# A change to a kernel

A Trainium2 kernel in Tile for eight cores. Each change is traced through the code before it is run; then its result is given, and at the end why.

## The inputs

From the reference program:

~~~python
kernel_name = 'mk_early_fusion_d1_tok_img1024_r4_9833e4'
~~~

The reference program's inputs, by name, type and shape, before any split over the cores:

~~~text
x: bfloat16 [32, 3, 96, 96]
txt: bfloat16 [32, 32, 256]
L0_tok_W: bfloat16 [768, 256]
L0_tok_b: bfloat16 [256]
L0_tok_cls_token: bfloat16 [1, 1, 256]
L0_tok_pos_embedding: bfloat16 [1, 37, 256]
L0_tok_gamma: bfloat16 [256]
L0_tok_beta: bfloat16 [256]
L0_attn_Wq: bfloat16 [256, 1024]
L0_attn_Wk: bfloat16 [256, 1024]
L0_attn_Wv: bfloat16 [256, 1024]
L0_attn_Wo: bfloat16 [1024, 256]
L0_attn_rel_bias_table: bfloat16 [32, 16]
L0_ffn_gate_w: bfloat16 [256, 8]
L0_ffn_Wu: bfloat16 [8, 256, 64]
L0_ffn_Wv: bfloat16 [8, 256, 64]
L0_ffn_Wo: bfloat16 [8, 64, 256]
~~~

## The kernel

This version passes the check below.

~~~python
import math
import ml_dtypes
import numpy as np
import concourse.bass as bass
import concourse.tile as tile
from concourse import mybir
from concourse.replica_groups import get_cc_xor_peer_info
BF = mybir.dt.bfloat16
FH = mybir.dt.float16
F32 = mybir.dt.float32
ACT = mybir.ActivationFunctionType
ALU = mybir.AluOpType
AX = mybir.AxisListType
NB = 4
SI = 37
ST = 32
S = SI + ST
E = 256
H = 16
def input_shard_spec():
    cores = ("core_a", "core_b", "hbm")
    return {"x": (cores, None, None, None), "txt": (cores, None, None)}
def _bucket_onehot():
    rel = np.arange(-(S - 1), S)
    nb, max_exact, max_distance = 16, 8, 128
    out = (rel > 0).astype(np.int32) * nb
    rp = np.abs(rel)
    safe = np.maximum(rp, 1).astype(np.float32)
    large = max_exact + (
        np.log(safe / np.float32(max_exact)).astype(np.float32)
        / np.float32(math.log(max_distance / max_exact))
        * np.float32(nb - max_exact)
    ).astype(np.int32)
    large = np.minimum(large, nb - 1)
    bucket = out + np.where(rp < max_exact, rp, large)
    return (np.arange(32)[:, None] == bucket[None, :]).astype(np.float32)
C_ID = 0
C_TOK = 128
C_IOTA = C_TOK + 2 * SI
CA_W = C_IOTA + 8
C_HOT = 0
C_ANTI = 2 * S
CH_W = C_ANTI + S
def _constants():
    a = np.zeros((128, CA_W), np.float32)
    a[:, C_ID : C_ID + 128] = np.eye(128)
    for b in range(2):
        o = C_TOK + b * SI
        for i in range(SI):
            a[i, o + i] = 1.0
        a[SI, o] = 1.0
        a[SI + 1, o + 1 : o + SI] = 1.0
    a[:, C_IOTA : C_IOTA + 8] = np.arange(8)
    c = np.zeros((S, CH_W), np.float32)
    c[:32, C_HOT : C_HOT + 2 * S - 1] = _bucket_onehot()[:, ::-1]
    for i in range(S):
        c[S - 1 - i, C_ANTI + i] = 1.0
    e = np.zeros((8, 512), np.float32)
    for k in range(8):
        e[k, k * 64 : (k + 1) * 64] = 0.5
    return [m.astype(ml_dtypes.bfloat16) for m in (a, c, e)]
def kernel(tc, ins, outs):
    nc = tc.nc
    out = outs[0]
    x, txt = ins["x"], ins["txt"]
    cadram, chdram, cedram = [
        nc.inline_tensor(m, name=f"kconst{i}") for i, m in enumerate(_constants())
    ]
    ddram = nc.dram_tensor("relbias", [H, 2 * S], BF)
    import contextlib
    ET = mybir.EngineType
    NP = 4
    with contextlib.ExitStack() as es:
        sb = es.enter_context(tc.sbuf_pool(name="sb", bufs=1))
        wk = es.enter_context(tc.sbuf_pool(name="wk", bufs=4))
        pp = es.enter_context(tc.psum_pool(name="pp", bufs=1))
        es.enter_context(
            tc.manual_schedule(engines={ET.PE, ET.Activation, ET.DVE, ET.SP, ET.Pool})
        )
        N0 = 2 * SI
        TN = [N0, N0, 128]
        C0 = [0, N0, 2 * N0]
        order = (2, 0, 1)
        def big(dtype=F32):
            shape = [128, 2, 512] if dtype == F32 else [128, 2, 1024]
            return pp.tile(shape, dtype, name="big", tag="big", bufs=2)
        def one(tag, dtype=F32):
            shape = [128, 512] if dtype == F32 else [128, 1024]
            return pp.tile(shape, dtype, name=tag, tag=tag, bufs=1)
        def accum():
            return pp.tile([128, 2, 512], F32, name="acc", tag="acc", bufs=1)
        nc.scalar.preload_act_table_set("natural_log_exp_and_others")
        XS = sb.tile([72, 1536], BF, name="XS")
        nc.sync.dma_start(
            out=XS[:], in_=x[:, :, :, :].rearrange("b c (h i) w -> (b c h) (i w)", h=6)
        )
        HT_ = sb.tile([128, E], BF, name="HT_")
        nc.scalar.dma_start(out=HT_[:], in_=txt[:, :, :].rearrange("b s e -> (b s) e"))
        def wload(name, src, k, eng=None):
            t = sb.tile([128, k, src.shape[-1]], BF, name=name)
            (eng or nc.sync).dma_start(out=t[:], in_=src.rearrange("(k p) e -> p k e", p=128))
            return t
        CA = sb.tile([128, CA_W], BF, name="CA")
        nc.sync.dma_start(out=CA[:], in_=cadram[:, :])
        TW = wload("TW", ins["L0_tok_W"][:, :], 6, nc.scalar)
        ADD = sb.tile([SI + 2, E], BF, name="ADD")
        nc.sync.dma_start(out=ADD[0:SI, :], in_=ins["L0_tok_pos_embedding"][0, :, :])
        CH = sb.tile([S, CH_W], BF, name="CH")
        nc.scalar.dma_start(out=CH[:], in_=chdram[:, :])
        nc.sync.dma_start(out=ADD[SI : SI + 1, :], in_=ins["L0_tok_cls_token"][0, :, :])
        nc.sync.dma_start(out=ADD[SI + 1 : SI + 2, :], in_=ins["L0_tok_b"][:].unsqueeze(0))
        TAB = sb.tile([32, H], BF, name="TAB")
        nc.sync.dma_start(out=TAB[:], in_=ins["L0_attn_rel_bias_table"][:, :])
        WQ = wload("WQ", ins["L0_attn_Wq"][:, :], 2)
        WK = wload("WK", ins["L0_attn_Wk"][:, :], 2)
        PTs = [[sb.tile([128, NB, SI], BF, name=f"PT{ih}{c}") for c in range(3)] for ih in range(2)]
        for ih in range(2):
            for c in range(3):
                nc.gpsimd.memset(PTs[ih][c][:, :, 0:1], 0.0)
        GAM = sb.tile([2 * SI, E], BF, name="GAM")
        nc.gpsimd.dma_start(out=GAM[:], in_=ins["L0_tok_gamma"][:].unsqueeze(0).to_broadcast([2 * SI, E]))
        BET = sb.tile([2 * SI, E], BF, name="BET")
        nc.gpsimd.dma_start(out=BET[:], in_=ins["L0_tok_beta"][:].unsqueeze(0).to_broadcast([2 * SI, E]))
        CE = sb.tile([8, 512], BF, name="CE")
        nc.gpsimd.dma_start(out=CE[:], in_=cedram[:, :])
        ident = CA[:, C_ID : C_ID + 128]
        ZW = sb.tile([128, 512], BF, name="ZW")
        nc.vector.memset(ZW[:], 0.0)
        def warm(n, dst, cols=512):
            for _ in range(n):
                nc.tensor.matmul(dst[:, 0:cols], lhsT=ZW[:, 0:128], rhs=ZW[:, 0:cols], start=True, stop=True)
        warm(6, one("pc"))
        EPS = sb.tile([128, 1], F32, name="EPS")
        nc.vector.memset(EPS[:], 1e-5)
        ONES = sb.tile([128, 64], BF, name="ONES")
        nc.vector.memset(ONES[:], 1.0)
        ONS = sb.tile([S, S], BF, name="ONS")
        nc.gpsimd.memset(ONS[:], 1.0)
        BT = sb.tile([S, H, S], BF, name="BT")
        EB = sb.tile([S, H, S], BF, name="EB")
        PB = sb.tile([128, NP, 2, NB * S], BF, name="PB")
        V = sb.tile([128, NB, 1024], FH, name="V")
        nc.gpsimd.memset(V[64:128], 0.0)
        nc.gpsimd.memset(PB[64:128], 0.0)
        EV = [sb.tile([TN[t], 8, E], BF, name=f"EV{t}") for t in range(3)]
        V8 = sb.tile([128, 3, 8], F32, name="V8")
        nc.gpsimd.memset(V8[:], 0.0)
        I8 = sb.tile([128, 3, 8], mybir.dt.uint32, name="I8")
        nc.gpsimd.memset(I8[:], 0)
        for t in range(3):
            nc.gpsimd.memset(EV[t][:], 0.0)
        cc = es.enter_context(
            tc.collective(replica_groups=[list(range(8))], shared_outs=[EV[t][:] for t in range(3)], sems=3)
        )
        XR = []
        for ih in range(2):
            xr = sb.tile([72, 6, 8, 16], BF, name=f"XR{ih}")
            src = XS[:].rearrange("p (i w j) -> p w i j", i=16, w=6)[:, :, ih * 8 : ih * 8 + 8, :]
            nc.vector.tensor_copy(out=xr[:], in_=src)
            XR.append(xr)
        pts = [big(BF), big(BF)]
        for ih in range(2):
            for wp in range(6):
                nc.tensor.transpose(
                    pts[ih][:, 0, wp * 72 : (wp + 1) * 72], XR[ih][:, wp].rearrange("p i j -> p (i j)"),
                    ident[0:72, 0:72],
                )
        def patch_evac(ih, c, eng):
            dst = PTs[ih][c][:, :, 1:SI].rearrange("p b (h w) -> p b h w", h=6)
            src = pts[ih][:, 0, 0:432].rearrange("p (w b c h) -> p c b h w", w=6, c=3, b=NB)[:, c]
            if eng == 0:
                nc.vector.tensor_copy(out=dst, in_=src)
            else:
                nc.scalar.copy(dst, src)
        def rstd(dst, var):
            nc.scalar.activation(dst, var, ACT.Ln, bias=EPS[0 : dst.shape[0], :])
            nc.scalar.activation(dst, dst, ACT.Exp, scale=-0.5)
        def bn(src, n):
            st = wk.tile([128, 6], F32, name="st")
            nc.vector.bn_stats(out=st[0:n, :], in_=src)
            return st
        def aggr(st, n):
            mv = wk.tile([128, 2], F32, name="mv")
            nc.vector.bn_aggr(out=mv[0:n, :], in_=st[0:n, :])
            rs = wk.tile([128, 1], F32, name="rs")
            rstd(rs[0:n, :], mv[0:n, 1:2])
            return mv, rs
        def normed(src, n, mv, rs):
            hn = wk.tile([128, E], FH, name="hn")
            nc.vector.tensor_scalar(
                out=hn[0:n, :], in0=src, scalar1=mv[0:n, 0:1], scalar2=rs[0:n, :], op0=ALU.subtract, op1=ALU.mult
            )
            return hn
        stT = bn(HT_[:], 128)
        I16 = sb.tile([128, 128], FH, name="I16")
        nc.vector.tensor_copy(out=I16[:], in_=ident)
        ident16 = I16[:]
        lnT = aggr(stT, 128)
        hnT = normed(HT_[:], 128, *lnT)
        for c in range(3):
            patch_evac(0, c, 0)
            patch_evac(1, c, 1)
        ph = []
        def embed(t):
            p = one("pc") if t == 0 else accum()[:, 0, :]
            ph.append(p[0:N0, 0:E])
            nc.tensor.matmul(
                ph[t], lhsT=CA[0 : SI + 2, C_TOK : C_TOK + N0], rhs=ADD[:, :], start=True, stop=False
            )
            for i, (c, ih) in enumerate([(0, 0), (0, 1), (1, 0), (1, 1), (2, 0), (2, 1)]):
                nc.tensor.matmul(
                    ph[t], lhsT=PTs[ih][c][:].rearrange("p b t -> p (b t)")[:, N0 * t : N0 * (t + 1)],
                    rhs=TW[:, 2 * c + ih, :], start=False, stop=(i == 5),
                )
        warm(3, one("pd"))
        pb = one("pc")
        nc.tensor.matmul(
            pb[0:H, 0 : 2 * S], lhsT=TAB[:, :], rhs=CH[0:32, C_HOT : C_HOT + 2 * S], start=True, stop=True
        )
        DB = sb.tile([H, 2 * S], BF, name="DB")
        nc.scalar.activation(DB[:], pb[0:H, 0 : 2 * S], ACT.Exp)
        nc.sync.dma_start(out=ddram[:, :], in_=DB[:])
        WV = wload("WV", ins["L0_attn_Wv"][:, :], 2)
        src = ddram[:, 0:S]
        nc.sync.dma_start(out=BT[:], in_=bass.AP(src.tensor, src.offset, [[1, S], [2 * S, H], [1, S]]))
        WO = wload("WO", ins["L0_attn_Wo"][:, :], 8)
        GW = wload("GW", ins["L0_ffn_gate_w"][:, :], 2)
        FU = sb.tile([128, 2, 512], BF, name="FU")
        FV = sb.tile([128, 2, 512], BF, name="FV")
        for W, nm in ((FU, "L0_ffn_Wu"), (FV, "L0_ffn_Wv")):
            for k in range(2):
                nc.sync.dma_start(
                    out=W[:, k, :].rearrange("p (e r) -> p e r", e=8),
                    in_=ins[nm][:, k * 128 : (k + 1) * 128, :].rearrange("e p r -> p e r"),
                )
        FO = wload("FO", ins["L0_ffn_Wo"][:, :, :].rearrange("e r d -> (e r) d"), 4)
        HNI = sb.tile([128, 2, NB * SI], FH, name="HNI")
        HNT = sb.tile([128, 2, 128], FH, name="HNT")
        ptT = one("pd", FH)
        for k in range(2):
            nc.tensor.transpose(ptT[:, k * 128 : (k + 1) * 128], hnT[:, k * 128 : (k + 1) * 128], ident16)
        nc.scalar.copy(HNT[:].rearrange("p k s -> p (k s)"), ptT[:, 0:256])
        embed(0)
        embed(1)
        QT = sb.tile([128, 8, NB * S], FH, name="QT")
        KT = sb.tile([128, 8, NB * S], FH, name="KT")
        def seq_cols(dst, j0, nj, s0, s1):
            return dst[:, j0 : j0 + nj, :].rearrange("p j (b s) -> p j b s", b=NB)[:, :, :, s0:s1]
        def qk_text(W):
            p = big()
            for j in range(8):
                for k in range(2):
                    nc.tensor.matmul(
                        p[:, j // 4, (j % 4) * 128 : (j % 4 + 1) * 128],
                        lhsT=W[:, k, j * 128 : (j + 1) * 128], rhs=HNT[:, k, :],
                        start=(k == 0), stop=(k == 1), skip_group_check=True,
                    )
            return p
        def qk_text_evac(p, dst, half):
            src = p[:, half, :].rearrange("p (j b s) -> p j b s", j=4, b=NB)
            nc.scalar.copy(seq_cols(dst, 4 * half, 4, SI, S), src)
        VP = [sb.tile([128, 1024], FH, name=f"VP{t}") for t in range(3)]
        def project_v(t, p):
            n = TN[t]
            for g in range(2):
                for k in range(2):
                    lhs = HNT[:, k, :] if t == 2 else HNI[:, k, N0 * t : N0 * (t + 1)]
                    nc.tensor.matmul(
                        p[0:n, g, :], lhsT=lhs, rhs=WV[:, k, g * 512 : (g + 1) * 512],
                        start=(k == 0), stop=(k == 1),
                    )
            return p
        def evac_v(p, t, eng):
            n = TN[t]
            src, dst = p[0:n].rearrange("p g c -> p (g c)"), VP[t][0:n, :]
            if eng == 0:
                nc.vector.tensor_copy(out=dst, in_=src)
            else:
                nc.scalar.copy(dst, src)
            for bb in range(4 if t == 2 else 2):
                if t == 2:
                    nc.sync.dma_start(out=V[SI:S, bb, :], in_=VP[t][32 * bb : 32 * bb + 32, :])
                else:
                    nc.sync.dma_start(out=V[0:SI, 2 * t + bb, :], in_=VP[t][SI * bb : SI * bb + SI, :])
        pq = qk_text(WQ)
        pk = qk_text(WK)
        HI = sb.tile([N0, 2, E], FH, name="HI")
        hi = [HI[:, t, :] for t in range(2)]
        xh = [None, None]
        def ln1_a(t, ln):
            xh[t] = wk.tile([N0, E], F32, name="xh")
            nc.vector.scalar_tensor_tensor(
                out=xh[t][:], in0=ph[t], scalar=ln[0][0:N0, 0:1], in1=GAM[:], op0=ALU.subtract, op1=ALU.mult
            )
        def ln1_b(t, ln):
            nc.vector.scalar_tensor_tensor(
                out=hi[t], in0=xh[t][:], scalar=ln[1][0:N0, :], in1=BET[:], op0=ALU.mult, op1=ALU.add
            )
        pti = [None, None]
        hns = [None, None]
        def hn_transpose(t):
            pti[t] = one("pd" if t == 0 else "pc", FH)
            for k in range(2):
                nc.tensor.transpose(
                    pti[t][:, k * N0 : (k + 1) * N0], hns[t][0:N0, k * 128 : (k + 1) * 128], ident16[0:N0, 0:N0]
                )
            nc.vector.tensor_copy(
                out=HNI[:, :, C0[t] : C0[t] + N0], in_=pti[t][:, 0 : 2 * N0].rearrange("p (k s) -> p k s", k=2)
            )
        ln10 = aggr(bn(ph[0], N0), N0)
        ln1_a(0, ln10)
        st1 = bn(ph[1], N0)
        qk_text_evac(pq, QT, 0)
        ln1_b(0, ln10)
        ln11 = aggr(st1, N0)
        st0 = bn(hi[0], N0)
        qk_text_evac(pq, QT, 1)
        ln1_a(1, ln11)
        ln20 = aggr(st0, N0)
        ln1_b(1, ln11)
        qk_text_evac(pk, KT, 0)
        st1 = bn(hi[1], N0)
        ln21 = aggr(st1, N0)
        hns[0] = normed(hi[0], N0, *ln20)
        pvT = project_v(2, accum())
        hn_transpose(0)
        hns[1] = normed(hi[1], N0, *ln21)
        pv0 = project_v(0, big())
        hn_transpose(1)
        qk_text_evac(pk, KT, 1)
        evac_v(pvT, 2, 1)
        evac_v(pv0, 0, 1)
        def qk_image(j0, nj, p):
            for i, W in enumerate((WQ, WK)):
                for j in range(nj):
                    for k in range(2):
                        nc.tensor.matmul(
                            p[:, i, j * 148 : (j + 1) * 148],
                            lhsT=W[:, k, (j0 + j) * 128 : (j0 + j + 1) * 128], rhs=HNI[:, k, :],
                            start=(k == 0), stop=(k == 1), skip_group_check=True,
                        )
            return p
        def qk_image_evac(p, j0, nj, first):
            for i, dst in enumerate((QT, KT)):
                src = p[:, i, 0 : nj * 148].rearrange("p (j b s) -> p j b s", j=nj, b=NB)
                if i == 0 and first:
                    nc.scalar.copy(seq_cols(dst, j0, nj, 0, SI), src)
                else:
                    nc.vector.tensor_copy(out=seq_cols(dst, j0, nj, 0, SI), in_=src)
        CT = sb.tile([128, 8, NB * S], FH, name="CT")
        CK = sb.tile([16, NB * S], F32, name="CK")
        STs, PRs, PDs, PCs, LDs, RDs = {}, {}, {}, {}, {}, {}
        def scores(j):
            st = big()
            STs[j] = st
            for b in range(NB):
                for p in range(2):
                    nc.tensor.matmul(
                        st[0:S, p, b * S : (b + 1) * S],
                        lhsT=KT[64 * p : 64 * p + 64, j, b * S : (b + 1) * S],
                        rhs=QT[64 * p : 64 * p + 64, j, b * S : (b + 1) * S],
                        start=True, stop=True, skip_group_check=True,
                    )
        def probs(j):
            PR = wk.tile([S, 2, NB, S], BF, name="PR")
            nc.scalar.activation(
                PR[:].rearrange("k p b q -> k p (b q)"), STs[j][0:S, :, 0 : NB * S], ACT.Exp, scale=0.125
            )
            PRs[j] = PR
        def biased(j):
            nc.vector.tensor_mul(
                out=PB[0:S, j % NP].rearrange("k p (b q) -> k p b q", b=NB), in0=PRs[j][:],
                in1=EB[:, 2 * j : 2 * j + 2, :].unsqueeze(2).to_broadcast([S, 2, NB, S]),
            )
        def denom(j):
            PDs[j] = one("pd")
            for p in range(2):
                nc.tensor.matmul(
                    PDs[j][64 * p : 64 * p + 64, 0 : NB * S], lhsT=ONES[:, :], rhs=PB[:, j % NP, p, :],
                    start=True, stop=True,
                )
        def context(j):
            PCs[j] = one("pc")
            for b in range(NB):
                for p in range(2):
                    h = 2 * j + p
                    nc.tensor.matmul(
                        PCs[j][64 * p : 64 * p + 64, b * S : (b + 1) * S],
                        lhsT=V[:, b, h * 64 : (h + 1) * 64], rhs=PB[:, j % NP, p, b * S : (b + 1) * S],
                        start=True, stop=True, skip_group_check=True,
                    )
        def logden(j, check=True):
            LDs[j] = wk.tile([128, NB * S], F32, name="ld")
            nc.scalar.activation(LDs[j][:], PDs[j][:, 0 : NB * S], ACT.Ln)
            if check:
                nc.sync.dma_start(out=CK[2 * j : 2 * j + 2, :], in_=LDs[j][0:128:64, :])
        def inverse(j):
            RDs[j] = wk.tile([128, NB * S], F32, name="rd")
            nc.scalar.activation(RDs[j][:], LDs[j][:], ACT.Exp, scale=-1.0)
        def divide(j):
            pc = PCs[j][:, 0 : NB * S].rearrange("p (b s) -> p b s", b=NB)
            rv = RDs[j][:].rearrange("p (b s) -> p b s", b=NB)
            nc.vector.tensor_mul(
                out=CT[:, j, 0:148].rearrange("p (b s) -> p b s", b=NB), in0=pc[:, :, 0:SI], in1=rv[:, :, 0:SI]
            )
            nc.vector.tensor_mul(
                out=CT[:, j, 148:276].rearrange("p (b s) -> p b s", b=NB), in0=pc[:, :, SI:S], in1=rv[:, :, SI:S]
            )
        def views(acc):
            return [acc[0:N0, 0, 0:E], acc[0:N0, 0, E : 2 * E], acc[:, 1, 0:E]]
        def residual(acc):
            nc.tensor.matmul(
                acc[0:N0, 0, :], lhsT=ident[0:N0, 0:N0], rhs=HI[:].rearrange("p t e -> p (t e)"),
                start=True, stop=False, skip_group_check=True,
            )
            nc.tensor.matmul(acc[:, 1, 0:E], lhsT=ident, rhs=HT_[:], start=True, stop=False, skip_group_check=True)
        def out_proj(j, H2):
            for t in range(3):
                n = TN[t]
                nc.tensor.matmul(
                    H2[t], lhsT=CT[:, j, C0[t] : C0[t] + n], rhs=WO[:, j, :], start=False, stop=(j == 7),
                    skip_group_check=True,
                )
        def expand_bias(i):
            h0, nh = ((0, 7), (7, 7), (14, 2))[i]
            pe = one("pd" if i % 2 == 0 else "pc")
            nc.tensor.matmul(
                pe[0:S, 0 : nh * S], lhsT=CH[:, C_ANTI : C_ANTI + S],
                rhs=BT[:, h0 : h0 + nh, :].rearrange("p h q -> p (h q)"), start=True, stop=True,
            )
            nc.vector.tensor_copy(
                out=EB[:, h0 : h0 + nh, :].rearrange("p h q -> p (h q)"), in_=pe[0:S, 0 : nh * S]
            )
        expand_bias(0)
        p0 = qk_image(0, 3, big())
        qk_image_evac(p0, 0, 3, True)
        expand_bias(1)
        expand_bias(2)
        pv1 = project_v(1, accum())
        evac_v(pv1, 1, 1)
        p1 = qk_image(3, 3, big())
        scores(0)
        probs(0)
        qk_image_evac(p1, 3, 3, False)
        biased(0)
        scores(1)
        probs(1)
        p2 = qk_image(6, 2, accum())
        denom(0)
        logden(0)
        qk_image_evac(p2, 6, 2, False)
        biased(1)
        scores(2)
        inverse(0)
        probs(2)
        acc = accum()
        H2 = views(acc)
        residual(acc)
        scores(3)
        biased(2)
        for j in range(8):
            context(j)
            divide(j)
            if j + 1 < 8:
                denom(j + 1)
                logden(j + 1)
            if j + 3 < 8:
                probs(j + 3)
                biased(j + 3)
            if j + 1 < 8:
                inverse(j + 1)
            if j + 4 < 8:
                scores(j + 4)
            if j >= 1:
                out_proj(j - 1, H2)
        out_proj(7, H2)
        HM = sb.tile([128, 2, NB * S], FH, name="HM")
        SG = sb.tile([128, 4, NB * S], FH, name="SG")
        GT = sb.tile([8, NB * S], FH, name="GT")
        DV = sb.tile([128, 3], F32, name="DV")
        th = sb.tile([128, 3], F32, name="th")
        EQ = sb.tile([128, 3, 2, 8], F32, name="EQ")
        WT = sb.tile([128, 3, 2], F32, name="WT")
        EW = sb.tile([128, 3, 2, 8], FH, name="EW")
        O = [sb.tile([TN[t], E], BF, name=f"O{t}") for t in range(3)]
        OK = sb.tile([32, 2], BF, name="OK")
        MX = sb.tile([32, 2], F32, name="MX")
        NOK = sb.tile([1, 1], mybir.dt.int32, name="NOK")
        def safe_rows():
            nc.vector.tensor_reduce(
                out=MX[0:16, 0:1], in_=CK[:], axis=AX.X, op=ALU.max, apply_absolute_value=True
            )
            nc.vector.tensor_reduce(
                out=MX[:, 1:2], in_=TAB[:], axis=AX.X, op=ALU.max, apply_absolute_value=True
            )
            nc.vector.tensor_single_scalar(out=OK[0:16, 0:1], in_=MX[0:16, 0:1], scalar=40.0, op=ALU.is_le)
            nc.vector.tensor_single_scalar(out=OK[:, 1:2], in_=MX[:, 1:2], scalar=23.0, op=ALU.is_le)
        def safe_count():
            pn = one("pc")
            nc.tensor.matmul(pn[0:1, 0:1], lhsT=OK[0:16, 0:1], rhs=ONES[0:16, 0:1], start=True, stop=False)
            nc.tensor.matmul(pn[0:1, 0:1], lhsT=OK[:, 1:2], rhs=ONES[0:32, 0:1], start=False, stop=True)
            nc.vector.tensor_copy(out=NOK[:], in_=pn[0:1, 0:1])
        def finish(H2, O, check):
            pw = big()
            warm(8, pw[:, 0, :])
            pt3 = big(FH)
            ln3, hn3 = {}, {}
            st3 = {2: bn(H2[2], 128), 0: bn(H2[0], N0)}
            def aggr_only(t):
                n = TN[t]
                mv = wk.tile([128, 2], F32, name="mv")
                nc.vector.bn_aggr(out=mv[0:n, :], in_=st3[t][0:n, :])
                ln3[t] = (mv, wk.tile([128, 1], F32, name="rs"))
            def ln_half(t, i):
                n = TN[t]
                mv, rs = ln3[t]
                if i == 0:
                    nc.scalar.activation(rs[0:n, :], mv[0:n, 1:2], ACT.Ln, bias=EPS[0:n, :])
                else:
                    nc.scalar.activation(rs[0:n, :], rs[0:n, :], ACT.Exp, scale=-0.5)
            aggr_only(2)
            st3[1] = bn(H2[1], N0)
            aggr_only(0)
            aggr_only(1)
            ln_half(2, 0)
            ln_half(0, 0)
            ln_half(2, 1)
            ln_half(1, 0)
            ln_half(0, 1)
            ln_half(1, 1)
            hn3[2] = normed(H2[2], 128, *ln3[2])
            nm = wk.tile([128, 1], F32, name="nm")
            nc.vector.scalar_tensor_tensor(
                out=nm[0:N0, :], in0=ln3[1][0][0:N0, 0:1], scalar=-1.0, in1=ln3[1][1][0:N0, :],
                op0=ALU.mult, op1=ALU.mult,
            )
            hn3[0] = normed(H2[0], N0, *ln3[0])
            hn3[1] = wk.tile([128, E], FH, name="hn")
            nc.scalar.activation(
                hn3[1][0:N0, :], H2[1], ACT.Identity, scale=ln3[1][1][0:N0, :], bias=nm[0:N0, :]
            )
            nc.scalar.preload_act_table_set("silu_and_others")
            for t in order:
                n = TN[t]
                for k in range(2):
                    nc.tensor.transpose(
                        pt3[:, 0, k * 276 + C0[t] : k * 276 + C0[t] + n], hn3[t][0:n, k * 128 : (k + 1) * 128],
                        ident16[0:n, 0:n],
                    )
                if t != 1:
                    warm(2 if t == 2 else 1, pw[:, 0, :])
                dst = HM[:, :, C0[t] : C0[t] + n]
                src = pt3[:, 0, 0:552].rearrange("p (k s) -> p k s", k=2)[:, :, C0[t] : C0[t] + n]
                nc.vector.tensor_copy(out=dst, in_=src)
            pg = one("pd")
            LG = [pg[0 : TN[t], t * 8 : t * 8 + 8] for t in range(3)]
            for t in order:
                n = TN[t]
                for k in range(2):
                    nc.tensor.matmul(
                        LG[t], lhsT=HM[:, k, C0[t] : C0[t] + n], rhs=GW[:, k, :],
                        start=(k == 0), stop=(k == 1), skip_group_check=True,
                    )
            PUV, SU, SV = {}, {}, {}
            def expert(c):
                p = big()
                PUV[c] = p
                for i, W in enumerate((FU, FV)):
                    for k in range(2):
                        nc.tensor.matmul(
                            p[:, i, 0 : NB * S], lhsT=W[:, k, 128 * c : 128 * (c + 1)], rhs=HM[:, k, :],
                            start=(k == 0), stop=(k == 1),
                        )
            def act_u(c):
                SU[c] = wk.tile([128, NB * S], FH, name="su")
                nc.scalar.activation(SU[c][:], PUV[c][:, 0, 0 : NB * S], ACT.Silu)
            def mul_v(c):
                SV[c] = wk.tile([128, NB * S], FH, name="sv")
                nc.vector.tensor_mul(out=SV[c][:], in0=PUV[c][:, 1, 0 : NB * S], in1=SU[c][:])
            expert(0)
            expert(1)
            for t in order:
                nc.vector.max(out=V8[0 : TN[t], t, :], in_=LG[t])
            nc.vector.tensor_sub(out=DV[:], in0=V8[:, :, 0], in1=V8[:, :, 1])
            for t in order:
                nc.vector.max_index(out=I8[0 : TN[t], t, :], in_max=V8[0 : TN[t], t, :], in_values=LG[t])
            nc.scalar.activation(th[:], DV[:], ACT.Tanh, scale=0.5)
            act_u(0)
            nc.vector.tensor_tensor(
                out=EQ[:], in0=CA[:, C_IOTA : C_IOTA + 8].unsqueeze(1).unsqueeze(1).to_broadcast([128, 3, 2, 8]),
                in1=I8[:, :, 0:2].unsqueeze(3).to_broadcast([128, 3, 2, 8]), op=ALU.is_equal,
            )
            nc.vector.tensor_scalar_add(out=WT[:, :, 0], in0=th[:], scalar1=1.0)
            nc.vector.tensor_scalar(
                out=WT[:, :, 1], in0=th[:], scalar1=-1.0, scalar2=1.0, op0=ALU.mult, op1=ALU.add
            )
            nc.vector.tensor_mul(out=EW[:], in0=EQ[:], in1=WT[:].unsqueeze(3).to_broadcast([128, 3, 2, 8]))
            pgt = one("pc")
            for t in order:
                n = TN[t]
                for i in range(2):
                    nc.tensor.matmul(
                        pgt[0:8, C0[t] : C0[t] + n], lhsT=EW[0:n, t, i, :], rhs=ident[0:n, 0:n],
                        start=(i == 0), stop=(i == 1), skip_group_check=True,
                    )
            nc.scalar.copy(GT[:], pgt[0:8, 0:276])
            act_u(1)
            mul_v(0)
            if check:
                safe_rows()
            mul_v(1)
            def gate(c):
                p = one("pd" if c % 2 == 0 else "pc")
                nc.tensor.matmul(
                    p[:, 0 : NB * S], lhsT=CE[:, c * 128 : (c + 1) * 128], rhs=GT[:], start=True, stop=True
                )
                if c % 2 == 0:
                    nc.vector.tensor_mul(out=SG[:, c, :], in0=p[:, 0 : NB * S], in1=SV[c][:])
                else:
                    gx = wk.tile([128, NB * S], FH, name="gx")
                    nc.scalar.copy(gx[:], p[:, 0 : NB * S])
                    nc.vector.tensor_mul(out=SG[:, c, :], in0=gx[:], in1=SV[c][:])
            def ffn_out(c):
                for t in order:
                    n = TN[t]
                    nc.tensor.matmul(
                        H2[t], lhsT=SG[:, c, C0[t] : C0[t] + n], rhs=FO[:, c, :], start=False, stop=(c == 3),
                        skip_group_check=True,
                    )
            gate(0)
            expert(2)
            act_u(2)
            mul_v(2)
            gate(1)
            expert(3)
            act_u(3)
            mul_v(3)
            ffn_out(0)
            gate(2)
            ffn_out(1)
            gate(3)
            ffn_out(2)
            if check:
                safe_count()
            ffn_out(3)
            nc.vector.tensor_copy(out=O[2][:], in_=H2[2])
            nc.scalar.copy(O[0][:], H2[0])
            nc.vector.tensor_copy(out=O[1][:], in_=H2[1])
        finish(H2, O, True)
        nok = nc.values_load(NOK[0:1, 0:1], min_val=0, max_val=48)
        with tc.If(nok < 48):
            pb = one("pc")
            nc.tensor.matmul(
                pb[0:H, 0 : 2 * S], lhsT=TAB[:, :], rhs=CH[0:32, C_HOT : C_HOT + 2 * S], start=True, stop=True
            )
            nc.vector.tensor_scalar_mul(out=DB[:], in0=pb[0:H, 0 : 2 * S], scalar1=8.0)
            nc.sync.dma_start(out=ddram[:, :], in_=DB[:])
            src = ddram[:, 0:S]
            nc.sync.dma_start(out=BT[:], in_=bass.AP(src.tensor, src.offset, [[1, S], [2 * S, H], [1, S]]))
            SC = sb.tile([S, 2, NB, S], BF, name="SC")
            NM = sb.tile([S, 2 * NB], BF, name="NM")
            DG = sb.tile([S, 2, NB, S], BF, name="DG")
            acc2 = accum()
            residual(acc2)
            for j in range(8):
                st = big()
                STs[j] = st
                for p in range(2):
                    nc.tensor.matmul(
                        st[0:S, p, 0 : NB * S], lhsT=CH[:, C_ANTI : C_ANTI + S],
                        rhs=BT[:, 2 * j + p, :].unsqueeze(1).to_broadcast([S, NB, S]),
                        start=True, stop=False, skip_group_check=True,
                    )
                for b in range(NB):
                    for p in range(2):
                        nc.tensor.matmul(
                            st[0:S, p, b * S : (b + 1) * S],
                            lhsT=KT[64 * p : 64 * p + 64, j, b * S : (b + 1) * S],
                            rhs=QT[64 * p : 64 * p + 64, j, b * S : (b + 1) * S],
                            start=False, stop=False, skip_group_check=True,
                        )
                nc.vector.tensor_copy(out=SC[:].rearrange("k p b q -> k p (b q)"), in_=st[0:S, :, 0 : NB * S])
                pm = one("pd", BF)
                for i in range(2 * NB):
                    nc.tensor.transpose(pm[0:S, 70 * i : 70 * i + S], SC[:, i // NB, i % NB, :], ident[0:S, 0:S])
                nc.vector.tensor_reduce(
                    out=NM[:], in_=pm[0:S, 0 : 140 * NB].rearrange("q (i k) -> q i k", k=70)[:, :, 0:S],
                    axis=AX.X, op=ALU.max, negate=True,
                )
                nc.vector.tensor_mul(
                    out=DG[:].rearrange("k p b q -> k (p b) q"),
                    in0=ident[0:S, 0:S].unsqueeze(1).to_broadcast([S, 2 * NB, S]),
                    in1=NM[:].unsqueeze(2).to_broadcast([S, 2 * NB, S]),
                )
                for p in range(2):
                    nc.tensor.matmul(
                        st[0:S, p, 0 : NB * S], lhsT=ONS[:], rhs=DG[:, p].rearrange("k b q -> k (b q)"),
                        start=False, stop=True, skip_group_check=True,
                    )
                nc.scalar.activation(PB[0:S, j % NP], st[0:S, :, 0 : NB * S], ACT.Exp, scale=0.125)
                denom(j)
                context(j)
                logden(j, False)
                inverse(j)
                divide(j)
                out_proj(j, views(acc2))
            OF = [sb.tile([TN[t], E], BF, name=f"OF{t}") for t in range(3)]
            finish(views(acc2), OF, False)
            for t in order:
                nc.gpsimd.tensor_copy(out=O[t][:], in_=OF[t][:])
        for arm in tc.SwitchCoreId([ET.Pool], n=256):
            r = arm.logical % 8
            peer = get_cc_xor_peer_info(arm.logical, r, node_id_4=arm.node_id_4)
            for t in order:
                cc.remote_dma(
                    EV[t][:, r, :], O[t][:], remote_sem=cc.sems[t], pid=peer.peer_pid,
                    routing_id=peer.peer_routing_id, dma_engine_mask=peer.peer_dma_mask,
                )
            if r == 0:
                inc = sum(
                    bin(get_cc_xor_peer_info(arm.logical ^ q, q, node_id_4=arm.node_id_4).peer_dma_mask).count("1")
                    for q in range(8)
                )
                for t in order:
                    cc.wait_inc(cc.sems[t], inc, acquire=[EV[t][:]])
        ov = out[:, :, :].rearrange("(r b) s e -> b s r e", b=NB)
        for t in order:
            nb, n, s0 = (NB, ST, SI) if t == 2 else (2, SI, 0)
            for b in range(nb):
                eng = nc.scalar if b % 2 else nc.sync
                eng.dma_start(
                    out=ov[b if t == 2 else 2 * t + b, s0 : s0 + n], in_=EV[t][n * b : n * b + n]
                )
~~~

## The check

Each version is built for the chip and then run in the instruction-level simulator with its race detector on. The run must end, and the outputs must be finite and agree with the reference within bounds. A version can fail by a data race, a semaphore race, a deadlock, NaN or inf, wrong values, a read of memory that it has not written, or a refusal by the build. The simulator fills memory that was never written with NaN and refuses most reads of bytes that still belong to an earlier tile. Tile gives a tile its slot at its first write; tiles of one tag take their slots in the order in which the code first writes them, while other ready work may be reordered; a deadlock over slots is found when the kernel is built.

## Change 1, to the kernel above

~~~diff
--- before.py
+++ after.py
@@ -55,15 +55,12 @@
     c[:32, C_HOT : C_HOT + 2 * S - 1] = _bucket_onehot()[:, ::-1]
     for i in range(S):
         c[S - 1 - i, C_ANTI + i] = 1.0
-    e = np.zeros((8, 512), np.float32)
-    for k in range(8):
-        e[k, k * 64 : (k + 1) * 64] = 0.5
-    return [m.astype(ml_dtypes.bfloat16) for m in (a, c, e)]
+    return [m.astype(ml_dtypes.bfloat16) for m in (a, c)]
 def kernel(tc, ins, outs):
     nc = tc.nc
     out = outs[0]
     x, txt = ins["x"], ins["txt"]
-    cadram, chdram, cedram = [
+    cadram, chdram = [
         nc.inline_tensor(m, name=f"kconst{i}") for i, m in enumerate(_constants())
     ]
     ddram = nc.dram_tensor("relbias", [H, 2 * S], BF)
@@ -88,7 +85,9 @@
             shape = [128, 512] if dtype == F32 else [128, 1024]
             return pp.tile(shape, dtype, name=tag, tag=tag, bufs=1)
         def accum():
-            return pp.tile([128, 2, 512], F32, name="acc", tag="acc", bufs=1)
+            return [one("ac0"), one("ac1")]
+        def banks(p):
+            return p if isinstance(p, list) else [p[:, 0, :], p[:, 1, :]]
         nc.scalar.preload_act_table_set("natural_log_exp_and_others")
         XS = sb.tile([72, 1536], BF, name="XS")
         nc.sync.dma_start(
@@ -121,8 +120,6 @@
         nc.gpsimd.dma_start(out=GAM[:], in_=ins["L0_tok_gamma"][:].unsqueeze(0).to_broadcast([2 * SI, E]))
         BET = sb.tile([2 * SI, E], BF, name="BET")
         nc.gpsimd.dma_start(out=BET[:], in_=ins["L0_tok_beta"][:].unsqueeze(0).to_broadcast([2 * SI, E]))
-        CE = sb.tile([8, 512], BF, name="CE")
-        nc.gpsimd.dma_start(out=CE[:], in_=cedram[:, :])
         ident = CA[:, C_ID : C_ID + 128]
         ZW = sb.tile([128, 512], BF, name="ZW")
         nc.vector.memset(ZW[:], 0.0)
@@ -202,7 +199,7 @@
             patch_evac(1, c, 1)
         ph = []
         def embed(t):
-            p = one("pc") if t == 0 else accum()[:, 0, :]
+            p = one("pc") if t == 0 else one("ac0")
             ph.append(p[0:N0, 0:E])
             nc.tensor.matmul(
                 ph[t], lhsT=CA[0 : SI + 2, C_TOK : C_TOK + N0], rhs=ADD[:, :], start=True, stop=False
@@ -266,17 +263,21 @@
                 for k in range(2):
                     lhs = HNT[:, k, :] if t == 2 else HNI[:, k, N0 * t : N0 * (t + 1)]
                     nc.tensor.matmul(
-                        p[0:n, g, :], lhsT=lhs, rhs=WV[:, k, g * 512 : (g + 1) * 512],
+                        banks(p)[g][0:n, :], lhsT=lhs, rhs=WV[:, k, g * 512 : (g + 1) * 512],
                         start=(k == 0), stop=(k == 1),
                     )
             return p
         def evac_v(p, t, eng):
             n = TN[t]
-            src, dst = p[0:n].rearrange("p g c -> p (g c)"), VP[t][0:n, :]
-            if eng == 0:
-                nc.vector.tensor_copy(out=dst, in_=src)
+            if isinstance(p, list):
+                pieces = [(p[g][0:n, :], VP[t][0:n, g * 512 : (g + 1) * 512]) for g in range(2)]
             else:
-                nc.scalar.copy(dst, src)
+                pieces = [(p[0:n].rearrange("p g c -> p (g c)"), VP[t][0:n, :])]
+            for src, dst in pieces:
+                if eng == 0:
+                    nc.vector.tensor_copy(out=dst, in_=src)
+                else:
+                    nc.scalar.copy(dst, src)
             for bb in range(4 if t == 2 else 2):
                 if t == 2:
                     nc.sync.dma_start(out=V[SI:S, bb, :], in_=VP[t][32 * bb : 32 * bb + 32, :])
@@ -335,14 +336,14 @@
                 for j in range(nj):
                     for k in range(2):
                         nc.tensor.matmul(
-                            p[:, i, j * 148 : (j + 1) * 148],
+                            banks(p)[i][:, j * 148 : (j + 1) * 148],
                             lhsT=W[:, k, (j0 + j) * 128 : (j0 + j + 1) * 128], rhs=HNI[:, k, :],
                             start=(k == 0), stop=(k == 1), skip_group_check=True,
                         )
             return p
         def qk_image_evac(p, j0, nj, first):
             for i, dst in enumerate((QT, KT)):
-                src = p[:, i, 0 : nj * 148].rearrange("p (j b s) -> p j b s", j=nj, b=NB)
+                src = banks(p)[i][:, 0 : nj * 148].rearrange("p (j b s) -> p j b s", j=nj, b=NB)
                 if i == 0 and first:
                     nc.scalar.copy(seq_cols(dst, j0, nj, 0, SI), src)
                 else:
@@ -407,15 +408,15 @@
                 out=CT[:, j, 148:276].rearrange("p (b s) -> p b s", b=NB), in0=pc[:, :, SI:S], in1=rv[:, :, SI:S]
             )
         def views(acc):
-            return [acc[0:N0, 0, 0:E], acc[0:N0, 0, E : 2 * E], acc[:, 1, 0:E]]
+            return [acc[0][0:N0, 0:E], acc[0][0:N0, E : 2 * E], acc[1][:, 0:E]]
         def residual(acc):
             nc.tensor.matmul(
-                acc[0:N0, 0, :], lhsT=ident[0:N0, 0:N0], rhs=HI[:].rearrange("p t e -> p (t e)"),
+                acc[0][0:N0, :], lhsT=ident[0:N0, 0:N0], rhs=HI[:].rearrange("p t e -> p (t e)"),
                 start=True, stop=False, skip_group_check=True,
             )
-            nc.tensor.matmul(acc[:, 1, 0:E], lhsT=ident, rhs=HT_[:], start=True, stop=False, skip_group_check=True)
+            nc.tensor.matmul(acc[1][:, 0:E], lhsT=ident, rhs=HT_[:], start=True, stop=False, skip_group_check=True)
         def out_proj(j, H2):
-            for t in range(3):
+            for t in order:
                 n = TN[t]
                 nc.tensor.matmul(
                     H2[t], lhsT=CT[:, j, C0[t] : C0[t] + n], rhs=WO[:, j, :], start=False, stop=(j == 7),
@@ -476,12 +477,11 @@
         out_proj(7, H2)
         HM = sb.tile([128, 2, NB * S], FH, name="HM")
         SG = sb.tile([128, 4, NB * S], FH, name="SG")
-        GT = sb.tile([8, NB * S], FH, name="GT")
-        DV = sb.tile([128, 3], F32, name="DV")
-        th = sb.tile([128, 3], F32, name="th")
+        DV = sb.tile([128, 3, 2], F32, name="DV")
+        th = sb.tile([128, 3, 2], F32, name="th")
         EQ = sb.tile([128, 3, 2, 8], F32, name="EQ")
-        WT = sb.tile([128, 3, 2], F32, name="WT")
         EW = sb.tile([128, 3, 2, 8], FH, name="EW")
+        ES = sb.tile([128, 3, 8], FH, name="ES")
         O = [sb.tile([TN[t], E], BF, name=f"O{t}") for t in range(3)]
         OK = sb.tile([32, 2], BF, name="OK")
         MX = sb.tile([32, 2], F32, name="MX")
@@ -505,7 +505,6 @@
             warm(8, pw[:, 0, :])
             pt3 = big(FH)
             ln3, hn3 = {}, {}
-            st3 = {2: bn(H2[2], 128), 0: bn(H2[0], N0)}
             def aggr_only(t):
                 n = TN[t]
                 mv = wk.tile([128, 2], F32, name="mv")
@@ -518,27 +517,26 @@
                     nc.scalar.activation(rs[0:n, :], mv[0:n, 1:2], ACT.Ln, bias=EPS[0:n, :])
                 else:
                     nc.scalar.activation(rs[0:n, :], rs[0:n, :], ACT.Exp, scale=-0.5)
+            st3 = {2: bn(H2[2], 128)}
             aggr_only(2)
+            st3[0] = bn(H2[0], N0)
+            aggr_only(0)
             st3[1] = bn(H2[1], N0)
-            aggr_only(0)
             aggr_only(1)
             ln_half(2, 0)
+            ln_half(2, 1)
             ln_half(0, 0)
-            ln_half(2, 1)
+            ln_half(0, 1)
             ln_half(1, 0)
-            ln_half(0, 1)
             ln_half(1, 1)
-            hn3[2] = normed(H2[2], 128, *ln3[2])
             nm = wk.tile([128, 1], F32, name="nm")
             nc.vector.scalar_tensor_tensor(
-                out=nm[0:N0, :], in0=ln3[1][0][0:N0, 0:1], scalar=-1.0, in1=ln3[1][1][0:N0, :],
-                op0=ALU.mult, op1=ALU.mult,
-            )
+                out=nm[:], in0=ln3[2][0][:, 0:1], scalar=-1.0, in1=ln3[2][1][:], op0=ALU.mult, op1=ALU.mult,
+            )
+            hn3[2] = wk.tile([128, E], FH, name="hn")
+            nc.scalar.activation(hn3[2][:], H2[2], ACT.Identity, scale=ln3[2][1][:], bias=nm[:])
             hn3[0] = normed(H2[0], N0, *ln3[0])
-            hn3[1] = wk.tile([128, E], FH, name="hn")
-            nc.scalar.activation(
-                hn3[1][0:N0, :], H2[1], ACT.Identity, scale=ln3[1][1][0:N0, :], bias=nm[0:N0, :]
-            )
+            hn3[1] = normed(H2[1], N0, *ln3[1])
             nc.scalar.preload_act_table_set("silu_and_others")
             for t in order:
                 n = TN[t]
@@ -577,75 +575,75 @@
             def mul_v(c):
                 SV[c] = wk.tile([128, NB * S], FH, name="sv")
                 nc.vector.tensor_mul(out=SV[c][:], in0=PUV[c][:, 1, 0 : NB * S], in1=SU[c][:])
+            def gate(c):
+                p = one("pd" if c % 2 == 0 else "pc")
+                for t in order:
+                    n = TN[t]
+                    nc.tensor.matmul(
+                        p[:, C0[t] : C0[t] + n],
+                        lhsT=ES[0:n, t, 2 * c : 2 * c + 2].unsqueeze(2).to_broadcast([n, 2, 64]),
+                        rhs=ident[0:n, 0:n], start=True, stop=True, skip_group_check=True,
+                    )
+                gx = wk.tile([128, NB * S], FH, name="gx")
+                nc.scalar.activation(gx[:], p[:, 0 : NB * S], ACT.Copy, scale=0.5)
+                GX[c] = gx
+            def gated(c):
+                nc.vector.tensor_mul(out=SG[:, c, :], in0=GX[c][:], in1=SV[c][:])
+            def ffn_out(c):
+                for t in order:
+                    n = TN[t]
+                    nc.tensor.matmul(
+                        H2[t], lhsT=SG[:, c, C0[t] : C0[t] + n], rhs=FO[:, c, :], start=False, stop=(c == 3),
+                        skip_group_check=True,
+                    )
+            GX = {}
             expert(0)
             expert(1)
             for t in order:
                 nc.vector.max(out=V8[0 : TN[t], t, :], in_=LG[t])
-            nc.vector.tensor_sub(out=DV[:], in0=V8[:, :, 0], in1=V8[:, :, 1])
+            nc.vector.tensor_sub(out=DV[:], in0=V8[:, :, 0:2], in1=V8[:, :, 1::-1])
             for t in order:
                 nc.vector.max_index(out=I8[0 : TN[t], t, :], in_max=V8[0 : TN[t], t, :], in_values=LG[t])
             nc.scalar.activation(th[:], DV[:], ACT.Tanh, scale=0.5)
             act_u(0)
+            act_u(1)
             nc.vector.tensor_tensor(
                 out=EQ[:], in0=CA[:, C_IOTA : C_IOTA + 8].unsqueeze(1).unsqueeze(1).to_broadcast([128, 3, 2, 8]),
                 in1=I8[:, :, 0:2].unsqueeze(3).to_broadcast([128, 3, 2, 8]), op=ALU.is_equal,
             )
-            nc.vector.tensor_scalar_add(out=WT[:, :, 0], in0=th[:], scalar1=1.0)
-            nc.vector.tensor_scalar(
-                out=WT[:, :, 1], in0=th[:], scalar1=-1.0, scalar2=1.0, op0=ALU.mult, op1=ALU.add
-            )
-            nc.vector.tensor_mul(out=EW[:], in0=EQ[:], in1=WT[:].unsqueeze(3).to_broadcast([128, 3, 2, 8]))
-            pgt = one("pc")
-            for t in order:
-                n = TN[t]
-                for i in range(2):
-                    nc.tensor.matmul(
-                        pgt[0:8, C0[t] : C0[t] + n], lhsT=EW[0:n, t, i, :], rhs=ident[0:n, 0:n],
-                        start=(i == 0), stop=(i == 1), skip_group_check=True,
-                    )
-            nc.scalar.copy(GT[:], pgt[0:8, 0:276])
-            act_u(1)
+            nc.vector.scalar_tensor_tensor(
+                out=EW[:].rearrange("p t i e -> p (t i) e"),
+                in0=th[:].rearrange("p t i -> p (t i)").unsqueeze(2).to_broadcast([128, 6, 8]), scalar=1.0,
+                in1=EQ[:].rearrange("p t i e -> p (t i) e"), op0=ALU.add, op1=ALU.mult,
+            )
+            nc.vector.tensor_add(out=ES[:], in0=EW[:, :, 0, :], in1=EW[:, :, 1, :])
+            gate(0)
+            gate(1)
             mul_v(0)
+            expert(2)
+            mul_v(1)
+            act_u(2)
             if check:
                 safe_rows()
-            mul_v(1)
-            def gate(c):
-                p = one("pd" if c % 2 == 0 else "pc")
-                nc.tensor.matmul(
-                    p[:, 0 : NB * S], lhsT=CE[:, c * 128 : (c + 1) * 128], rhs=GT[:], start=True, stop=True
-                )
-                if c % 2 == 0:
-                    nc.vector.tensor_mul(out=SG[:, c, :], in0=p[:, 0 : NB * S], in1=SV[c][:])
-                else:
-                    gx = wk.tile([128, NB * S], FH, name="gx")
-                    nc.scalar.copy(gx[:], p[:, 0 : NB * S])
-                    nc.vector.tensor_mul(out=SG[:, c, :], in0=gx[:], in1=SV[c][:])
-            def ffn_out(c):
-                for t in order:
-                    n = TN[t]
-                    nc.tensor.matmul(
-                        H2[t], lhsT=SG[:, c, C0[t] : C0[t] + n], rhs=FO[:, c, :], start=False, stop=(c == 3),
-                        skip_group_check=True,
-                    )
-            gate(0)
-            expert(2)
-            act_u(2)
+            gated(0)
+            expert(3)
             mul_v(2)
-            gate(1)
-            expert(3)
             act_u(3)
-            mul_v(3)
             ffn_out(0)
             gate(2)
+            gated(1)
             ffn_out(1)
             gate(3)
+            mul_v(3)
+            gated(2)
             ffn_out(2)
             if check:
                 safe_count()
+            gated(3)
             ffn_out(3)
             nc.vector.tensor_copy(out=O[2][:], in_=H2[2])
             nc.scalar.copy(O[0][:], H2[0])
-            nc.vector.tensor_copy(out=O[1][:], in_=H2[1])
+            nc.scalar.copy(O[1][:], H2[1])
         finish(H2, O, True)
         nok = nc.values_load(NOK[0:1, 0:1], min_val=0, max_val=48)
         with tc.If(nok < 48):
~~~

### Trace

1. The diff, hunk by hunk.
- `_constants` returns two arrays; `cedram`, `CE` and its DMA go.
- `accum()` becomes `[one("ac0"), one("ac1")]`; `banks` is new.
- `embed(1)` takes only `ac0`.
- `project_v`, `evac_v`, `qk_image`, `qk_image_evac` index through `banks(p)` or the list.
- `views` and `residual` use `acc[0]`, `acc[1]`; `out_proj` runs in `order` (2, 0, 1).
- `GT`, `WT` go; `DV`, `th` grow to `[128, 3, 2]`; `ES` `[128, 3, 8]` FH is new.
- In `finish`: the statistics order changes; `hn3[2]` moves to ACT and `hn3[1]` to DVE.
- `gate` is rewritten with broadcast weights; `gated` is split off; the FFN order changes; `O[1]` is copied by ACT.

2. PSUM space. `big` holds 2 slots of 2 banks, `pc` and `pd` one bank each, and `ac0` and `ac1` one each: 4 + 2 + 2 = 8, the Trainium skill's eight 2 KiB banks. The old `acc` took the same two. SBUF loses `CE`, `GT` and `WT` and gains `ES` (48 bytes) plus a few bytes, so no sum is needed.

3. Slots of `ac0` and `ac1`. First writes of `ac0`: `embed(1)`, `project_v(2)`, `project_v(1)`, `p2`, `residual`, then `acc2`. `ac1` has the same list without `embed(1)`. Does `project_v(2)` overwrite `ph[1]` early? Its readers are `bn(ph[1], N0)` and `ln1_a(1, ln11)`, both written before `pvT = project_v(2, accum())`, so the slot's release waits on earlier instructions. `pv1` is evacuated before `p2`, and `qk_image_evac(p2, ...)` precedes `residual(acc)`. Every writer follows the old readers in code order.

4. List handling. Are there leftover uses of the old shape? `project_v` writes `banks(p)[g][0:n, :]`; for a `big` tile that is `p[:, g, :]` sliced again, an AP of 512 columns. For t=2, g=0 fills `ac0`, g=1 fills `ac1`, and the pieces copy them to `VP[2][:, 0:512]` and `[:, 512:1024]`. `qk_image(6, 2, accum())` fills columns 0:296 of each and the evacuation reads exactly 0:296. The remaining users, `views(acc2)` and `residual(acc2)`, take lists too.

5. Accumulation bits. `residual` starts all of `ac0` on 74 rows with one 512-column matmul, which covers H2[0] and H2[1], and `ac1[:, 0:256]` for H2[2]. `out_proj` and `ffn_out` use `start=False`, so they add. On rows 74 to 95 the quadrant's bits are set as well, but nothing reads those rows. The reordering in `out_proj` merely exchanges independent groups. In `finish`, DVE may read `ac1` while PE still writes `ac0`: different banks, no collision. `O[2]` reads `ac1` on DVE while `O[0]` and `O[1]` read `ac0` on ACT alone.

6. Layer norm. `nm[:]` = -mean·rs over 128 rows from `ln3[2]`, whose `mv` and `rs` were written with n = 128. ACT computes H2·rs + nm, equal to the old subtract and multiply. `hn3[1]` uses `normed` with n = 74. `aggr_only` runs for 2, 0, 1 after each matching `bn`, and `ln_half(t, 0)` precedes `ln_half(t, 1)` for every t. `wk` tags hold four slots, with three live `mv`, `rs` and `hn`; older `hn` tiles have their readers earlier. No gap appears.

7. Gate weights. `in0=V8[:, :, 0:2], in1=V8[:, :, 1::-1]`: the second view starts at element 1, goes to 0, two elements at step -1. Result: DV[...,0] = v0-v1 and DV[...,1] = v1-v0. Is a negative step legal? The Trainium skill accepts step ±1 for VectorE's packed modes, so the engine walks backwards; whether the AP slicer takes a negative step is not printed. Rows 74 to 127 of t = 0, 1 come from `nc.gpsimd.memset(V8[:], 0.0)`, so they are finite. tanh(0.5·DV)+1 gives 1+th and 1-th, the old `WT`. The `scalar_tensor_tensor` views are both [128, 6, 8]: `th` is contiguous as (t i), and `EQ` and `EW` as (t i) e. `ES` sums two one-hot rows element by element into FH; it is no reduction, and at most one term is non-zero when the indices differ, so fp16 costs nothing more than `EW` did.

8. The new matmul. `lhsT=ES[0:n, t, 2*c:2*c+2].unsqueeze(2).to_broadcast([n, 2, 64])`: K = n partitions from 0, 128 columns with steps [1, 2], [0, 64]. Output row m, column q is ES[q, t, 2c + m//64], the expert of row m since `FU` packs 64 columns per expert. c = 0 covers experts 0, 1; c = 3 covers 6, 7. The old `CE` one-hot gave the same with 0.5; now `scale=0.5` in the Copy does. Is a stepped stationary operand legal? The Trainium skill describes operands as start plus step/count pairs and weight steps from -1023 to 1024 under fast load; a repeat dim in the weights is not excluded, though it is not affirmed for this two-dim shape either. fp16 weights against bf16 `ident` already occurred with `EW`. The moving side in the fallback, `rhs=BT[...].unsqueeze(1).to_broadcast`, shows a 3-D operand against a 2-D output, but only for the moving operand. A residual build risk stays.

9. Zero regions in `gate`. Three matmuls with `start=True` land in one bank at columns 148:276, 0:74, 74:148. Each start clears bits, not data, and none accumulates, so all 276 columns are valid when `gx` reads 0:276. `GX = {}` is assigned before the first call.

10. Queue order, for a cycle. PE: e0, e1, g0, g1, e2, e3, f0, g2, f1, g3, f2, count, f3. ACT: th, u0, u1, gx0, gx1, u2, u3, gx2, gx3. DVE: max, sub, index, EQ, EW, ES, v0, v1, safe rows, gated0, v2, gated1, v3, gated2, NOK copy, gated3.
- g0 needs `pd` free of `LG`: max_index is earlier on DVE and needs only the logits and `V8`, which the max before it on DVE writes.
- e2 reuses the slot of e0: u0 and v0 precede it in code. e3 reuses e1: u1 and v1 precede it.
- g2 reuses `pd` after gx0, and g3 reuses `pc` after gx1.
- u2 waits on e2, which waits on v0, which needs only u0 on ACT. f0 needs gated0, needing gx0 and v0.
- `safe_count` takes `pc` after gx3; gx3 follows u3 and gx2, which need e3 and g2. Its DVE copy waits on PE after f2, and f2 needs gated2, earlier on DVE.
Each dependency points backwards in code order, so no cycle forms.

11. `gx`, `su`, `sv` each see four tiles for four slots; the second `finish` reuses them after the first's readers. ACT functions after the preload are Tanh, Silu and Copy; the earlier code used Copy there too, and the Trainium skill says copy is filler in every set. The scale is an immediate, legal for an ACTIVATE.

12. Removed names: `GT`, `WT`, `CE`, `cedram` have no remaining use. Unpacking two constants matches the two returned. The `CE` DMA had no other consumer.

13. Weighing. No data fault, slot cycle or unwritten read was found. The riskiest new access is the broadcast stationary operand in `gate`, followed by the reversed slice `1::-1`; both give right values by steps 7 and 8, and `start=True, stop=True` on disjoint columns closes the PSUM side. What is left is a builder refusal that no printed line supports. The forecast is a pass.

Verdict before the run: it passes the check (chance of passing: 80 in 100).

### Result

The version was refused by the build.

~~~text
AssertionError: matmul: the stationary operand (lhsT) lowers to [[24, 128], [1, 2], [0, 64]], which must be a [K, M] pattern with exactly one free dimension (got 3 dims including the partition dim); slice or rearrange lhsT so its free dims merge (the compiler back end: "RHS AP can only have one free dimension")
~~~

## Trying a fix

The message rejects the `lhsT` of the first matmul of `gate`. With t = 2, `ES[0:n, t, 2 * c : 2 * c + 2]` has a partition step of 3 * 8 = 24 over 128 rows, then step 1 over two experts. The change's `.unsqueeze(2).to_broadcast([n, 2, 64])` adds step 0 over 64. Steps 1 and 0 cannot merge, so two free dims remain where the stationary operand may have one. Step 8 left this open as a residual build risk. The repair can supply 128 adjacent weight columns per expert pair, held in memory. `ES` is the place: the VectorE add that fills it can read both halves of `EW` with a repeat of 64, and `gate` can then take a flat slice for all t and c. No other printed `lhsT` has a repeat; the one on `BT` in the fallback is a moving operand.

~~~diff
--- before.py
+++ after.py
@@ -482,5 +482,5 @@
         EQ = sb.tile([128, 3, 2, 8], F32, name="EQ")
         EW = sb.tile([128, 3, 2, 8], FH, name="EW")
-        ES = sb.tile([128, 3, 8], FH, name="ES")
+        ES = sb.tile([128, 3, 8, 64], FH, name="ES")
         O = [sb.tile([TN[t], E], BF, name=f"O{t}") for t in range(3)]
         OK = sb.tile([32, 2], BF, name="OK")
@@ -582,5 +582,5 @@
                     nc.tensor.matmul(
                         p[:, C0[t] : C0[t] + n],
-                        lhsT=ES[0:n, t, 2 * c : 2 * c + 2].unsqueeze(2).to_broadcast([n, 2, 64]),
+                        lhsT=ES[0:n, t, 2 * c : 2 * c + 2, :].rearrange("p e r -> p (e r)"),
                         rhs=ident[0:n, 0:n], start=True, stop=True, skip_group_check=True,
                     )
@@ -617,5 +617,8 @@
                 in1=EQ[:].rearrange("p t i e -> p (t i) e"), op0=ALU.add, op1=ALU.mult,
             )
-            nc.vector.tensor_add(out=ES[:], in0=EW[:, :, 0, :], in1=EW[:, :, 1, :])
+            nc.vector.tensor_add(
+                out=ES[:], in0=EW[:, :, 0, :].unsqueeze(3).to_broadcast([128, 3, 8, 64]),
+                in1=EW[:, :, 1, :].unsqueeze(3).to_broadcast([128, 3, 8, 64]),
+            )
             gate(0)
             gate(1)
~~~

The slice of `ES` now merges to step 1 over 128 columns. `ES` grows from 48 to 3072 bytes per partition; the printed SBUF tiles total roughly 125 KiB, below 208 KiB. The add's inputs have three free dims, as the `I8` operand of `EQ` already has. Instruction order and PSUM slots are unchanged. The reversed `V8` slice comes before `gate` and was traced without refusal, but its lowering and simulation are untested. That is the main remaining risk. Chance of passing: 85 in 100.

The patched version passed the check.

The pass confirms that a flat slice of `ES` is accepted as `lhsT`, and that the reversed `V8` slice passes too; the patched version was not run on a chip. The patch cures the fault. It gives up the small `ES`: the add now writes 1536 elements per partition where 24 sufficed. A separate copy that expands a small `ES` before `gate` would be another place to mend. All three hunks work together; none was tested alone.

## Why change 1 failed

Two free dimensions, each of more than one element, merge only when the outer step equals the inner step times the inner count; a repeat inside such a stepped dimension never meets that. That the stationary operand may have exactly one free dimension comes from the builder's message. Before the change the gate path kept to it: `EW[0:n, t, i, :]` and `CE[:, c * 128 : (c + 1) * 128]` are each a single run of adjacent columns.

On a chip. The build refuses this version, so no program exists and nothing reaches a chip.

The trace in hindsight. Step 8 picked the right line and asked "Is a stepped stationary operand legal?", then let it through because a repeat dim "is not excluded". The quoted range of -1023 to 1024 is a condition on the column step for fast weight load; it says nothing about how many free dimensions an operand may have.

The step had written out both pairs, and a merge test on them shows that they cannot become one. Every `lhsT` in the kernel before change 1 is one run of columns, or merges to one, as `PTs[ih][c][:].rearrange("p b t -> p (b t)")` does. Step 8 itself noted that the repeat in `BT` covers the moving side alone, yet step 13 called a refusal something "that no printed line supports".

Step 7's other doubt, the slice `1::-1`, is unchanged in the patched version, which passed.

To carry over. When a change gives a matmul's `lhsT` a new access pattern, by a broadcast, a slice or a rearrangement, write out its step and count pairs and test that the free ones merge into one; a multi-dimensional pattern seen on `rhs` does not show that `lhsT` may have one.
